# A change to a kernel

A Trainium2 kernel in Tile. Each change is traced through the code before it is run; then its result is given, and at the end why.

## The inputs

From the reference program:

~~~python
kernel_name = 'mk_adaln_ffn_d1_seqx_r2_033c92'
~~~

The reference program's inputs, by name, type and shape:

~~~text
x: float32 [32, 128, 2048]
condB_codebook: float32 [32]
L0_cond_weight: float32 [2048, 2048]
L0_cond_scale_log: float32 [2048, 16, 1]
L0_cond_lora_A: float32 [64, 2048]
L0_cond_lora_B: float32 [2048, 64]
L0_ffn_W_base: float32 [2048, 2048]
L0_ffn_b_base: float32 [2048]
L0_ffn_A_w: float32 [16, 2048]
L0_ffn_B_w: float32 [2048, 16]
L0_ffn_router_w: float32 [8, 2048]
L0_ffn_cores: float32 [8, 16, 16]
~~~

## The kernel

This version passes the check below. Parts that the changes do not touch are left out, as marked.

~~~python
from contextlib import ExitStack
import concourse.bass as bass
import concourse.tile as tile
from concourse import mybir
from concourse.bass import ts
from concourse.masks import make_identity
from concourse._compat import with_exitstack
F32 = mybir.dt.float32
BF16 = mybir.dt.bfloat16
U16 = mybir.dt.uint16
I32 = mybir.dt.int32
AF = mybir.ActivationFunctionType
ALU = mybir.AluOpType
AX = mybir.AxisListType
PSUM = bass.MemoryType.PSUM
DRAM = bass.MemoryType.DRAM
P = 128
BIG = 3.0e38
LORA_SCALE = 32.0 / 64.0
MIX_SCALE = 32.0 / 16.0
def quantizer_tables(nc, work, const, psum, cb):
    K = cb.shape[1]
    T = K - 1
    levels = K.bit_length() - 1
    assert K == 1 << levels
    top = work.tile([P, 1], F32, name="top")
    nc.vector.tensor_reduce(top, cb, AX.X, ALU.max, apply_absolute_value=True)
# ... lines 28 to 30 left out
    nc.vector.tensor_scalar(cb, cb, rtop, None, ALU.mult)
    t = work.tile([P, T], F32, name="t")
    nc.vector.tensor_tensor(t, cb[:, 0:T], cb[:, 1:K], ALU.add)
    nc.vector.tensor_scalar(t, t, 0.5, None, ALU.mult)
# ... lines 35 to 38 left out
    for d in range(levels):
        n = 1 << d
        first, apart = (K >> (d + 1)) - 1, K >> d
        node = t[:, first : first + (n - 1) * apart + 1 : apart]
        lo2 = work.tile([P, n, 2], F32, name=f"lo{d + 1}")
        hi2 = work.tile([P, n, 2], F32, name=f"hi{d + 1}")
        nc.vector.tensor_copy(lo2[:, :, 0], lo)
        nc.vector.tensor_tensor(lo2[:, :, 1], lo, node, ALU.max)
        nc.vector.tensor_tensor(hi2[:, :, 0], hi, node, ALU.min)
        nc.vector.tensor_copy(hi2[:, :, 1], hi)
        lo, hi = (a.rearrange("p n c -> p (n c)") for a in (lo2, hi2))
    before = work.tile([P, T, T], F32, name="before")
    nc.gpsimd.memset(before, 0.0)
    for m in range(1, T):
        nc.gpsimd.memset(before[:, m, 0:m], 1.0)
    place = work.tile([P, T], F32, name="place")
    nc.vector.tensor_reduce(place, before, AX.X, ALU.add)
    def inner(a, n):
        return a.unsqueeze(1).to_broadcast([P, n, a.shape[1]])
    def outer(a, n):
        return a.unsqueeze(2).to_broadcast([P, a.shape[1], n])
    less = work.tile([P, T, T], F32, name="less")
    nc.vector.tensor_tensor(less, inner(t, T), outer(t, T), ALU.is_equal)
    nc.vector.tensor_tensor(before, before, less, ALU.mult)
    nc.vector.tensor_tensor(less, inner(t, T), outer(t, T), ALU.is_lt)
    nc.vector.tensor_tensor(less, less, before, ALU.add)
    rank = work.tile([P, T], F32, name="rank")
    nc.vector.tensor_reduce(rank, less, AX.X, ALU.add)
    nc.vector.tensor_tensor(less, inner(rank, T), outer(place, T), ALU.is_equal)
    nc.vector.tensor_tensor(less, less, inner(t, T), ALU.mult)
    tsort = work.tile([P, T], F32, name="tsort")
    nc.vector.tensor_reduce(tsort, less, AX.X, ALU.add)
    leaf = work.tile([P, T, K], F32, name="leaf")
    below = work.tile([P, T, K], F32, name="below")
    nc.vector.tensor_tensor(leaf, outer(tsort, K), inner(lo, T), ALU.is_ge)
    nc.vector.tensor_tensor(below, outer(tsort, K), inner(hi, T), ALU.is_lt)
    nc.vector.tensor_tensor(leaf, leaf, below, ALU.mult)
    nc.vector.tensor_tensor(leaf, leaf, inner(cb, T), ALU.mult)
    step = psum.tile([P, T], F32, name="step")
    nc.vector.tensor_reduce(step, leaf, AX.X, ALU.add)
    neg_t = const.tile([P, T], F32, name="neg_t")
    nc.vector.tensor_scalar(neg_t, tsort, -1.0, 0.0, ALU.mult, ALU.add)
    return neg_t, step
def exp_exact(nc, work, out, x):
    shape = list(x.shape)
    v = nc.vector
    v.tensor_scalar(x, x, -87.0, 88.0, ALU.max, ALU.min)
    k = work.tile(shape, F32, name="exp_k")
    half = 1.5 * 2.0**23
    v.tensor_scalar(k, x, 1.44269504088896341, half, ALU.mult, ALU.add)
    v.tensor_scalar(k, k, half, None, ALU.subtract)
    r = work.tile(shape, F32, name="exp_r")
    v.scalar_tensor_tensor(r, k, -0.693359375, x, ALU.mult, ALU.add)
    v.scalar_tensor_tensor(r, k, 2.12194440e-4, r, ALU.mult, ALU.add)
    y = work.tile(shape, F32, name="exp_y")
    v.tensor_scalar(y, r, 1.9875691500e-4, None, ALU.mult)
    for c in (1.3981999507e-3, 8.3334519073e-3, 4.1665795894e-2, 1.6666665459e-1, 5.0000001201e-1):
        v.scalar_tensor_tensor(y, y, c, r, ALU.add, ALU.mult)
    v.tensor_tensor(y, y, r, ALU.mult)
    v.tensor_tensor(y, y, r, ALU.add)
    bits = work.tile(shape, I32, name="exp_bits")
    v.tensor_scalar(bits, k, 127.0, float(1 << 23), ALU.add, ALU.mult)
    v.scalar_tensor_tensor(out, y, 1.0, bits.bitcast(F32), ALU.add, ALU.mult)
@with_exitstack
def adaln_ffn_kernel(
    ctx: ExitStack,
    tc: tile.TileContext,
    xT: bass.AP,
    codebook: bass.AP,
    weight: bass.AP,
    scale_log: bass.AP,
    lora_A: bass.AP,
    lora_B: bass.AP,
    lora_BT: bass.AP,
    wbT: bass.AP,
    bias: bass.AP,
    raT: bass.AP,
    bwT: bass.AP,
    cores: bass.AP,
    outT: bass.AP,
):
# ... lines 120 to 128 stand in the diff
    NRA = raT.shape[2]
    Q = bwT.shape[0]
    E = NRA - Q
    K = codebook.shape[0]
    T = K - 1
    F = NM * P
    RP = 32
    TG = 1024
    HT = TG // 2
# ... lines 138 to 353 stand in the diff
    live = {}
    def load_x(tag, g, ih, th):
        x = xp.tile([P, HB, HT], F32, tag=tag, name=f"{tag}_{g}_{ih}{th}")
        for h in range(2):
            c = ts(h, HB // 2)
            nc.sync.dma_start(x[:, c], xTr[:, ts(2 * ih + h, HB // 2), ts(2 * g + th, HT)])
        live[tag] = x
# ... lines 361 to 367 stand in the diff
    def outer(out, in0, in1, piece):
        c = ts(piece, HB // 4)
        nc.vector.tensor_tensor(live[out][:, c], live[in0][:, c], live[in1][:, c], ALU.subtract)
    OPERAND = {1: "xA", 5: "xB", 6: "xC", 2: "xA", 3: "xB", 7: "xA", 4: "xC"}
    def inner(n, t):
        x = live[OPERAND[OUTER[n % 7]]]
        out = tp.tile([P, NK, QT], F32, tag=f"t{t}", name=f"t{t}_{n}")
        state["t", n, t] = out
        in0, in1 = {
            1: lambda: (blk(x, 0, 1), blk(x, 0, 0)),
            2: lambda: (blk(x, 1, 1), state["t", n, 1]),
            3: lambda: (blk(x, 1, 1), blk(x, 0, 1)),
            4: lambda: (state["t", n, 2], blk(x, 1, 0)),
        }[t]()
        nc.vector.tensor_tensor(out, in0, in1, ALU.subtract)
    def product(n):
        o, m = n // 7, INNER[n % 7]
        x = live[OPERAND[OUTER[o % 7]]]
        rhs = {1: (0, 0), 2: (1, 0), 3: (1, 1)}.get(m)
        rhs = blk(x, *rhs) if rhs else state["t", o, {4: 4, 5: 1, 6: 2, 7: 3}[m]]
        s = state["s", n]
        more = m in (2, 3)
        key = {1: "a", 2: "a", 6: "b", 5: "c", 3: "c", 7: "d", 4: "e"}[m]
        if not more:
            state["z", o, key] = ps_z.tile([P, NK, QT], F32, tag="z", name=f"z_{n}")
        z = state["z", o, key]
        per = 512 // QT
        for c in range(NK):
            for k in range(NK):
                nc.tensor.matmul(
                    z[:, c, :],
                    s[:, k, ts(c, P)],
                    rhs[:, k, :],
                    start=not more and k == 0 and c % per == 0,
                    stop=k == NK - 1 and c % per == per - 1,
                    skip_group_check=True,
                )
# ... lines 405 to 411 stand in the diff
        return state[t, o]
    def block(g, o, a, b, ps, how):
        kind = OUTER[o % 7]
        add = ALU.subtract if kind == 4 else ALU.add
        t = {1: "M1", 5: "M5", 6: "U2", 2: "M1", 3: "C12", 7: "U2", 4: "U2"}[kind]
        dst = blk(state[t, g], a, b)
        if kind in (1, 5):
            nc.scalar.copy(dst, ps) if how is None else how(dst)
        elif kind == 6:
            m1 = blk(state["M1", g], a, b)
            if how is None:
                nc.vector.tensor_tensor(dst, ps, m1, ALU.add)
            else:
                how(dst)
                nc.gpsimd.tensor_tensor(dst, dst, m1, ALU.add)
        elif how is None:
            nc.vector.tensor_tensor(dst, dst, ps, add)
        else:
            c = cp.tile([P, NK, QT], F32, tag="c", name=f"c_{o}_{a}{b}")
            how(c)
            nc.gpsimd.tensor_tensor(dst, dst, c, add)
    def after(n):
        o, m = n // 7, INNER[n % 7]
        g = o // 7
        z = {k: state.get(("z", o, k)) for k in "abcde"}
        if m == 1:
            if OUTER[o % 7] in (1, 5, 6):
                new({1: "M1", 5: "M5", 6: "U2"}[OUTER[o % 7]], g)
            nc.scalar.copy(temp("m1", o), z["a"])
        elif m == 6:
            nc.vector.tensor_tensor(temp("u2", o), z["b"], state["m1", o], ALU.add)
        elif m == 2:
            block(g, o, 0, 0, z["a"], None)
        elif m == 5:
            nc.scalar.copy(temp("m5", o), z["c"])
        elif m == 7:
            nc.vector.tensor_tensor(temp("u3", o), z["d"], state["u2", o], ALU.add)
            block(
                g, o, 1, 1, None,
                lambda d: nc.gpsimd.tensor_tensor(d, state["u3", o], state["m5", o], ALU.add),
            )
        elif m == 3:
            block(
                g, o, 0, 1, None,
                lambda d: nc.vector.tensor_tensor(d, z["c"], state["u2", o], ALU.add),
            )
        elif m == 4:
            block(
                g, o, 1, 0, None,
                lambda d: nc.vector.tensor_tensor(d, state["u3", o], z["e"], ALU.subtract),
            )
    def join(t, g, parts):
        u = state["U2", g]
        m5 = state["M5", g]
        out = new("C12", g) if t == "C12" else m5
        for a in range(2):
            for b in range(2):
                nc.gpsimd.tensor_tensor(blk(out, a, b), blk(u, a, b), blk(m5, a, b), ALU.add)
    def route(g, tag, ih, th):
        if (ih, th) == (0, 0):
            state["acc", g] = ps_m.tile([P, HT], F32, tag="m", name=f"acc_{g}")
        acc = state["acc", g]
        first, last = (ih == 0), (ih == 1)
        for c in range(HB):
            q = slice(RP * (2 * th + c % 2), RP * (2 * th + c % 2 + 1))
            nc.tensor.matmul(
                acc[q, :],
                rac[:, HB * ih + c, :],
                live[tag][:, c, :],
                start=first and c < 2,
                stop=last and c >= HB - 2,
                tile_position=(0, q.start),
                skip_group_check=True,
            )
    def route_out(g):
        accs = rp.tile([P, HT], F32, tag="accs", name=f"accs_{g}")
        nc.scalar.copy(accs, state["acc", g])
        state["accs", g] = accs
    def logits(g):
        ps = ps_m.tile([P, 4, 2, RP], F32, tag="m", name=f"ra_{g}")
        for j in range(4):
            nc.tensor.matmul(
                ps[:, j], state["accs", g][:, ts(j, P)], stack, start=True, stop=True
            )
        state["ra", g] = ps
    def softmax(g):
        ra = rp.tile([P, NSUB, NRA], F32, tag="ra", name=f"ra_sb_{g}")
        for h in range(2):
            nc.vector.tensor_copy(ra[:, 4 * h : 4 * h + 4, :], state["ra", g][:, :, h, 0:NRA])
        lg = ra[:, :, Q:NRA]
        stat = rp.tile([P, NSUB], F32, tag="stat", name=f"stat_{g}")
        nc.vector.tensor_reduce(stat, lg, AX.X, ALU.max)
        e = rp.tile([P, NSUB, E], F32, tag="e", name=f"e_{g}")
        nc.vector.tensor_tensor(e, lg, stat.unsqueeze(2).to_broadcast([P, NSUB, E]), ALU.subtract)
        nc.scalar.activation(e, e, AF.Exp)
        total = rp.tile([P, NSUB], F32, tag="total", name=f"total_{g}")
        nc.vector.tensor_reduce(total, e, AX.X, ALU.add)
        nc.vector.reciprocal(total, total)
        nc.vector.tensor_tensor(e, e, total.unsqueeze(2).to_broadcast([P, NSUB, E]), ALU.mult)
        z = rp.tile([P, NSUB, E, Q], F32, tag="zt", name=f"zt_{g}")
        for j in range(NSUB):
            nc.vector.tensor_tensor(
                z[:, j],
                e[:, j, :].unsqueeze(2).to_broadcast([P, E, Q]),
                ra[:, j, 0:Q].unsqueeze(1).to_broadcast([P, E, Q]),
                ALU.mult,
            )
        state["zt", g] = z.rearrange("p j e r -> p j (e r)")
    def flip(g, h):
        z = state["zt", g]
        ps = ps_m.tile([P, HT], F32, tag="m", name=f"zt_ps_{g}_{h}")
        for j in range(4):
            nc.tensor.transpose(ps[:, ts(j, P)], z[:, 4 * h + j, :], ident)
        nc.scalar.copy(z[:, 4 * h : 4 * h + 4, :].rearrange("p j c -> p (j c)"), ps)
    def mix(g, h):
        if h == 0:
            state["mx", g] = rp.tile([P, TG], F32, tag="mx", name=f"mx_{g}")
        ps = ps_m.tile([P, HT], F32, tag="m", name=f"mx_ps_{g}_{h}")
        zt = state["zt", g][:, 4 * h : 4 * h + 4, :].rearrange("p j c -> p (j c)")
        nc.tensor.matmul(ps, cores_sb.rearrange("p g q -> p (g q)"), zt, start=True, stop=True)
        nc.scalar.activation(
            state["mx", g][:, ts(h, HT)], ps, AF.Identity, bias=ones, scale=MIX_SCALE
        )
    def rest(t, g, ph, th, pair):
        out = state[t, g]
        c = slice(2 * pair, 2 * pair + 2)
        for d in range(2):
            ob = HB * ph + 2 * pair + d
            j = ob % 4
            ps = ps_m.tile([P, HT], F32, tag="m", name=f"r_{t}_{g}_{pair}{d}")
            nc.tensor.matmul(
                ps,
                bw_sb[RP * j : RP * j + Q + 1, ob // 4, :],
                state["mx", g][RP * j : RP * j + Q + 1, ts(th, HT)],
                start=True,
                stop=True,
            )
            state["r", d] = ps
        for d in range(2):
            o = out[:, 2 * pair + d, :]
            nc.vector.tensor_tensor(o, o, state["r", d], ALU.add)
        nc.gpsimd.tensor_tensor(out[:, c], out[:, c], state["xr", t, pair], ALU.add)
    def load_r(t, g, ph, th, pair):
        xr = xrp.tile([P, 2, HT], F32, tag="xr", name=f"xr_{t}_{g}_{pair}")
        nc.sync.dma_start(xr, xTr[:, HB * ph + 2 * pair : HB * ph + 2 * pair + 2, ts(2 * g + th, HT)])
        state["xr", t, pair] = xr
    def store(t, g, ph, th, pair):
        c = HB * ph + 2 * pair
        nc.sync.dma_start(outr[:, c : c + 2, ts(2 * g + th, HT)], state[t, g][:, 2 * pair : 2 * pair + 2])
    early, late = {}, {}
    def at(where, n, f, *args):
        where.setdefault(n, []).append((f, args))
    at(early, 0, lambda g: (route(g, "xA", 0, 0), route(g, "xB", 0, 1)))
    at(early, 1, lambda g: load_x("xC", g, 1, 1))
    at(early, 4, lambda g: route(g, "xC", 1, 1))
    at(early, 8, lambda g: load_x("xA", g, 1, 0))
    at(early, 11, lambda g: route(g, "xA", 1, 0))
    at(early, 15, lambda g: load_x("xB", g, 1, 1))
    at(early, 29, lambda g: load_x("xA", g, 0, 1))
    at(early, 43, lambda g: g + 1 < NG and (load_x("xA", g + 1, 0, 0), load_x("xB", g + 1, 0, 1)))
    for i in range(4):
        at(late, 1 + i, lambda g, i: outer("xB", "xB", "xA", i), i)
        at(late, 8 + i, lambda g, i: outer("xC", "xC", "xB", i), i)
        at(late, 22 + i, lambda g, i: outer("xC", "xC", "xA", i), i)
        at(late, 30 + i, lambda g, i: outer("xA", "xB", "xA", i), i)
    at(late, 11, route_out)
    at(late, 12, logits)
    at(late, 12, softmax)
    at(late, 15, lambda g: (flip(g, 0), flip(g, 1)))
    at(late, 17, lambda g: (mix(g, 0), mix(g, 1)))
    at(late, 22, lambda g: join("C12", g, None))
    at(late, 43, lambda g: join("C22", g, None))
    for t, n, ph, th in (("M1", 29, 0, 0), ("C12", 36, 0, 1), ("M5", 44, 1, 1), ("U2", 50, 1, 0)):
        for pair in range(4):
# ... lines 586 to 599 stand in the diff
                f(g, *args)
    for n in range(total + 8):
        do(early, n)
        o, j = n // 7, n % 7
# ... lines 604 to 609 stand in the diff
            if j == 2:
                inner(o, 4)
            if j in (5, 6) and o + 1 < total // 7:
                inner(o + 1, j - 4)
        if n + 3 < total and n < total:
            load_s(n + 3)
        if 1 <= n <= total:
            after(n - 1)
def _layouts(
    x, condB_codebook, L0_cond_weight, L0_cond_scale_log, L0_cond_lora_A, L0_cond_lora_B,
    L0_ffn_W_base, L0_ffn_b_base, L0_ffn_A_w, L0_ffn_B_w, L0_ffn_router_w, L0_ffn_cores,
):
# ... lines 622 to 628 stand in the diff
        "codebook": a["condB_codebook"],
        "weight": a["L0_cond_weight"].reshape(nm, P, ns, P).transpose(2, 1, 0, 3),
        "scale_log": a["L0_cond_scale_log"].reshape(nm, P, ns).transpose(1, 2, 0),
# ... lines 632 to 638 stand in the diff
        "cores": a["L0_ffn_cores"].reshape(-1, a["L0_ffn_cores"].shape[2]),
    }
def kernel(**inputs):
    import numpy as np
    import concourse.bacc as bacc
    from concourse.bass_utils import run_bass_kernel_spmd
    shape = np.asarray(inputs["x"]).shape
    nc = bacc.Bacc("TRN2", target_bir_lowering=False, num_devices=1)
    arrays, args = {}, []
    for name, v in _layouts(**inputs).items():
        v = np.ascontiguousarray(v)
        arrays[f"in_{name}"] = v
        args.append(
            nc.dram_tensor(f"in_{name}", v.shape, mybir.dt.from_np(v.dtype), kind="ExternalInput").ap()
        )
    n, d = shape[0] * shape[1], shape[2]
    args.append(nc.dram_tensor("outT", (d, n), F32, kind="ExternalOutput").ap())
    with tile.TileContext(nc) as tc:
        adaln_ffn_kernel(tc, *args)
    r = run_bass_kernel_spmd(nc, [arrays], core_ids=[0])
    return np.ascontiguousarray(r.results[0]["outT"].T).reshape(shape)
~~~

## The check

Each version is built for the chip and then run in the instruction-level simulator with its race detector on. The run must end, and the outputs must be finite and agree with the reference within bounds. A version can fail by a data race, a semaphore race, a deadlock, NaN or inf, wrong values, a read of memory that it has not written, or a refusal by the build. The simulator fills memory that was never written with NaN and refuses most reads of bytes that still belong to an earlier tile. Tile gives a tile its slot at its first write; tiles of one tag take their slots in the order in which the code first writes them, while other ready work may be reordered; a deadlock over slots is found when the kernel is built. The race detector takes semaphore waits and drains, with what follows from them, as order. Queue order serves between TensorE's matmuls and transposes, except in the row-tile case below; on another engine it does not order a compute instruction's write after an earlier compute instruction's read, whatever the distance. It also counts as data races, when nothing orders them, two engines on one PSUM bank and 32-partition quadrant, reads included; two matmuls from different row tiles of one tiling mode into one bank and quadrant; and two Pool instructions in which different Q7 cores both read or both write the same 16 partitions, the cores being counted from each operand's start partition. A wait on an engine's compute instruction covers its earlier compute instructions. Most reads of SBUF or PSUM bytes last written under another tensor's name are refused, padding included.

## Change 1, to the kernel above

~~~diff
--- before.py
+++ after.py
@@ -120,9 +120,10 @@
     nc = tc.nc
     D, N = xT.shape
     NS, _, NM, _ = weight.shape
-    NQ = wbT.shape[0]
+    NB = wbT.shape[0]
     OQ = wbT.shape[3]
-    O = NQ * OQ
+    O = NB * OQ
+    BC = OQ // 4
     NOB = O // P
     NI = D // P
     R = lora_A.shape[0]
@@ -138,216 +139,373 @@
     QT = TG // 4
     NG = N // TG
     NSUB = TG // P
+    OUTER = [1, 5, 6, 2, 3, 7, 4]
+    INNER = [1, 6, 2, 5, 7, 3, 4]
+    slot = {m: i for i, m in enumerate(OUTER)}
+    place = {m: i for i, m in enumerate((1, 2, 4, 5, 6, 3, 7))}
+    NK = NS // 4
+    HB = NK * 2
+    strip = [j * NK + k for k in range(NK) for j in range(4)]
     const = ctx.enter_context(tc.tile_pool(name="const", bufs=1))
     dram = ctx.enter_context(tc.tile_pool(name="dram", bufs=1, space=DRAM))
     rac = const.tile([P, NS, RP], F32, name="rac")
     nc.gpsimd.memset(rac, 0.0)
-    wc_dram = [dram.tile([P, NS, OQ], F32, name=f"wc_dram{oq}") for oq in range(NQ)]
+    cb = const.tile([P, K], F32, name="cb")
+    ident = const.tile([P, P], F32, name="ident")
+    ones = const.tile([P, 1], F32, name="ones")
+    stack = const.tile([P, 2, RP], F32, name="stack")
+    cores_sb = const.tile([P, 4, RP], F32, name="cores_sb")
+    bw_sb = const.tile([P, NOB // 4, P], F32, name="bw_sb")
+    def constants():
+        make_identity(nc, ident)
+        nc.gpsimd.memset(cores_sb, 0.0)
+        nc.gpsimd.tensor_copy(ones, ident[:, Q : Q + 1])
+        for j in range(1, 4):
+            nc.gpsimd.tensor_tensor(ones, ones, ident[:, RP * j + Q : RP * j + Q + 1], ALU.add)
+        for h in range(2):
+            nc.gpsimd.tensor_tensor(
+                stack[:, h], ident[:, 64 * h : 64 * h + RP], ident[:, 64 * h + RP : 64 * h + 64], ALU.add
+            )
+        for j in range(4):
+            nc.sync.dma_start(cores_sb[:, j, 0:Q], cores)
+            for rows, what in ((slice(RP * j, RP * j + Q), bwT), (slice(RP * j + Q, RP * j + Q + 1), bias)):
+                nc.sync.dma_start(bw_sb[rows], what.rearrange("q (n j p) -> q j n p", j=4, p=P)[:, j])
+    wc_dram = [dram.tile([P, 4, NB, 4, BC], F32, name=f"wc_dram{g}") for g in range(NK)]
+    s_dram = dram.tile([7, 7, P, NK, OQ], F32, name="s_dram")
+    UP = {1: 0, 2: 1, 7: 2, 4: 3}
+    MORE = {5: 0, 6: 1, 3: 2}
+    PAIRS = [(1, 2), (7, 4), (5, 6), (3,)]
+    cols = {}
+    def columns(g, b, up, more):
+        cols[g, b] = {
+            "up": up.rearrange("p (j b a c) -> p j b a c", j=4, b=2, a=2),
+            "more": more.rearrange("p (j b a c) -> p j b a c", j=3, b=2, a=2),
+        }
+    def fetch(g, b):
+        for j in range(4):
+            ih, col = j // 2, j % 2
+            nc.sync.dma_start(
+                cols[g, b]["up"][:, ih::2, col],
+                wc_dram[g][:, j, b].rearrange("p (h a) c -> p h a c", a=2),
+            )
+    def outer_w(v, g, b):
+        up, more = cols[g, b]["up"], cols[g, b]["more"]
+        def t(out, in0, in1, op):
+            out, in0, in1 = (x.rearrange("p b a c -> p (b a c)") for x in (out, in0, in1))
+            v.tensor_tensor(out, in0, in1, op)
+        t(more[:, 0], up[:, 2], up[:, 3], ALU.add)
+        t(more[:, 1], more[:, 0], up[:, 0], ALU.subtract)
+        t(up[:, 2], up[:, 0], up[:, 2], ALU.subtract)
+        t(more[:, 2], up[:, 1], more[:, 1], ALU.subtract)
+    def inner_w(v, z, w11, w21, w12, w22):
+        v.tensor_tensor(z[:, :, 0], w21, w22, ALU.add)
+        v.tensor_tensor(z[:, :, 1], z[:, :, 0], w11, ALU.subtract)
+        v.tensor_tensor(z[:, :, 3], w11, w21, ALU.subtract)
+        v.tensor_tensor(z[:, :, 2], w12, z[:, :, 1], ALU.subtract)
+    def some(g, b, ms):
+        which, at = ("up", UP) if ms[0] in UP else ("more", MORE)
+        return cols[g, b][which][:, at[ms[0]] : at[ms[0]] + len(ms)]
+    def inner_some(v, g, b, ms, z):
+        z = z.rearrange("p (o m c) -> p o m c", o=2, m=4)
+        y = some(g, b, ms)
+        inner_w(v, z[:, 0 : len(ms)], *(y[:, :, c, a] for c in range(2) for a in range(2)))
+        cols[g, b][ms] = z
+    def put(g, b, ms):
+        c = ts(b, BC)
+        y, z = some(g, b, ms), cols[g, b][ms]
+        step = slot[ms[-1]] - slot[ms[0]] or 1
+        to = s_dram[slot[ms[0]] : slot[ms[-1]] + 1 : step].rearrange("k m p g o -> p k m g o")
+        for n in range(len(ms)):
+            nc.sync.dma_start(to[:, n, 1:3, g, c], y[:, n, 1])
+            nc.sync.dma_start(to[:, n, 3:7, g, c], z[:, n])
+        nc.sync.dma_start(to[:, :, 0, g, c], y[:, :, 0, 0])
     with ExitStack() as sa:
         sa.enter_context(tc.manual_schedule())
-        big = sa.enter_context(tc.tile_pool(name="big", bufs=NQ))
+        big = sa.enter_context(tc.tile_pool(name="big", bufs=1))
+        wcp = sa.enter_context(tc.tile_pool(name="wcp", bufs=2))
+        wpool = sa.enter_context(tc.tile_pool(name="wpool", bufs=2))
         psum_t = sa.enter_context(tc.tile_pool(name="psum_t", bufs=1, space=PSUM))
         psum_d = sa.enter_context(tc.tile_pool(name="psum_d", bufs=1, space=PSUM))
-        psum_m = sa.enter_context(tc.tile_pool(name="psum_m", bufs=3, space=PSUM))
+        psum_m = sa.enter_context(tc.tile_pool(name="psum_m", bufs=2, space=PSUM))
         ca = sa.enter_context(tc.tile_pool(name="ca", bufs=1))
         scale = ca.tile([P, NS, NM], F32, name="scale")
         rscale = ca.tile([P, NS, NM], F32, name="rscale")
-        wpool = sa.enter_context(tc.tile_pool(name="wpool", bufs=2))
-        lora_BT_sb = ca.tile([R, NM, P], F32, name="lora_BT_sb")
+        lora_BT_sb = ca.tile([2 * R, NM // 2, P], F32, name="lora_BT_sb")
+        zp = sa.enter_context(tc.tile_pool(name="zp", bufs=2))
         strips = {}
-        def load(s):
-            w = wpool.tile([P, NM, P], F32, tag="w", name=f"w_{s}")
+        def load(i):
+            s = strip[i]
+            w = wpool.tile([P, NM, P], F32, tag="w", name=f"w_{i}")
             nc.sync.dma_start(w, weight[s])
-            la = wpool.tile([R, P], F32, tag="la", name=f"la_{s}", bufs=3)
-            nc.sync.dma_start(la, lora_A[:, ts(s, P)])
-            strips[s] = {"w": w, "la": la}
+            la = wpool.tile([2 * R, P], F32, tag="la", name=f"la_{i}", bufs=3)
+            for h in range(2):
+                nc.sync.dma_start(la[h * R : h * R + R], lora_A[:, ts(s, P)])
+            strips[i] = {"w": w, "la": la}
         with tc.tile_pool(name="tables", bufs=1) as tables:
             log = tables.tile([P, NS * NM], F32, name="log")
             nc.scalar.dma_start(log, scale_log.rearrange("p s m -> p (s m)"))
-            nc.scalar.dma_start(lora_BT_sb, lora_BT.rearrange("r (m p) -> r m p", p=P))
-            cb = const.tile([P, K], F32, name="cb")
+            for h in range(2):
+                nc.scalar.dma_start(
+                    lora_BT_sb[h * R : h * R + R], lora_BT.rearrange("r (m h p) -> r h m p", h=2, p=P)[:, h]
+                )
             nc.sync.dma_start(cb, codebook.partition_broadcast(P))
             load(0)
             load(1)
             exp_exact(nc, tables, scale.rearrange("p s m -> p (s m)"), log)
             nc.vector.reciprocal(rscale, scale)
             neg_t, step = quantizer_tables(nc, tables, const, psum_t, cb)
+        mpool = sa.enter_context(tc.tile_pool(name="mpool", bufs=2))
+        ypool = sa.enter_context(tc.tile_pool(name="ypool", bufs=1))
         apool = sa.enter_context(tc.tile_pool(name="apool", bufs=3))
-        mpool = sa.enter_context(tc.tile_pool(name="mpool", bufs=2))
         spool = sa.enter_context(tc.tile_pool(name="spool", bufs=2))
-        lora_B_sb = ca.tile([P, NM, R], F32, name="lora_B_sb")
+        cl = sa.enter_context(tc.tile_pool(name="cl", bufs=1))
+        lora_B_sb = zp.tile([P, NM, R], F32, tag="z", name="lora_B_sb")
         nc.sync.dma_start(lora_B_sb, lora_B.rearrange("(m p) r -> p m r", p=P))
-        ra_sb = ca.tile([P, NM, NRA], F32, name="ra_sb")
-        nc.sync.dma_start(ra_sb, raT)
         wb = []
-        for oq in range(NQ):
-            b = big.tile([P, NM, OQ], F32, tag="big", name=f"wb_{oq}")
+        for b in range(NB - 1):
+            t = big.tile([P, NM, OQ], F32, name=f"wb_{b}")
             for h in range(2):
                 m = ts(h, NM // 2)
-                (nc.sync if h == 0 else nc.scalar).dma_start(b[:, m, :], wbT[oq][:, m, :])
-            wb.append(b)
-        def delta(s):
-            d = psum_d.tile([P, NM, P], F32, tag="d", name=f"d_{s}")
+                (nc.sync if h == 0 else nc.scalar).dma_start(t[:, m, :], wbT[b][:, m, :])
+            wb.append(t)
+        ra_sb = cl.tile([P, NM, NRA], F32, name="ra_sb")
+        nc.sync.dma_start(ra_sb, raT)
+        NC = 4
+        CM = NM // NC
+        pieces = []
+        def load_piece():
+            c = len(pieces) % NC
+            t = wcp.tile([P, CM, OQ], F32, tag="wbp", name=f"wbp_{len(pieces)}")
+            nc.sync.dma_start(t, wbT[NB - 1][:, ts(c, CM), :])
+            pieces.append(t)
+        load_piece()
+        load_piece()
+        taken = iter(range(NC * (NS + 1)))
+        def delta(i):
+            d = psum_d.tile([P, NM, P], F32, tag="d", name=f"d_{i}")
             for m in range(NM):
+                h, n = m % 2, m // 2
+                rows = slice(h * R, h * R + R)
                 nc.tensor.matmul(
-                    d[:, m, :], lora_BT_sb[:, m, :], strips[s]["la"], start=True, stop=True
+                    d[:, h * (NM // 2) + n, :], lora_BT_sb[rows, n, :], strips[i]["la"][rows],
+                    start=True, stop=True,
                 )
-            strips[s]["d"] = d
-        def normalize(s):
-            w = strips[s]["w"]
-            a = apool.tile([P, NM, P], F32, tag="a", name=f"a_{s}")
+            strips[i]["d"] = d
+        def normalize(i):
+            w = strips[i]["w"]
+            a = apool.tile([P, NM, P], F32, tag="a", name=f"a_{i}")
             nc.gpsimd.tensor_copy(a.rearrange("p m i -> p (m i)"), cb[:, 0:1].to_broadcast([P, F]))
-            strips[s]["a"] = a
+            strips[i]["a"] = a
             nc.vector.scalar_tensor_tensor(
-                w, strips[s]["d"], LORA_SCALE, w, ALU.mult, ALU.add
+                w.rearrange("p (n h) i -> p h n i", h=2),
+                strips[i]["d"].rearrange("p (h n) i -> p h n i", h=2),
+                LORA_SCALE,
+                w.rearrange("p (n h) i -> p h n i", h=2),
+                ALU.mult,
+                ALU.add,
             )
             nc.gpsimd.tensor_tensor(
-                w, w, rscale[:, s, :].unsqueeze(2).to_broadcast([P, NM, P]), ALU.mult
-            )
-        def quantize(s, at):
-            q = strips[s]["w"].rearrange("p m i -> p (m i)")
-            a = strips[s]["a"].rearrange("p m i -> p (m i)")
+                w, w, rscale[:, strip[i], :].unsqueeze(2).to_broadcast([P, NM, P]), ALU.mult
+            )
+        def quantize(i, at):
+            q = strips[i]["w"].rearrange("p m i -> p (m i)")
+            a = strips[i]["a"].rearrange("p m i -> p (m i)")
             for r in range(T):
-                above = mpool.tile([P, F], BF16, tag="above", name=f"above_{s}_{r}")
+                above = mpool.tile([P, F], BF16, tag="above", name=f"above_{i}_{r}")
                 nc.scalar.activation(above, q, AF.Relu, bias=neg_t[:, r : r + 1])
                 nc.vector.copy_predicated(
                     a, above.bitcast(U16), step[:, r : r + 1].to_broadcast([P, F])
                 )
                 for do in at.get(r, []):
                     do()
-        def straight_through(s):
-            w, a = strips[s]["w"], strips[s]["a"]
-            nc.gpsimd.tensor_tensor(a, a, w, ALU.subtract)
-            nc.gpsimd.tensor_tensor(a, a, w, ALU.add)
-            nc.gpsimd.tensor_tensor(
-                a, a, scale[:, s, :].unsqueeze(2).to_broadcast([P, NM, P]), ALU.mult
-            )
-        lora_c = ca.tile([R, O + NRA], F32, name="lora_c")
-        def columns(oq):
-            return slice(oq * OQ, (oq + 1) * OQ) if oq < NQ else slice(O, O + NRA)
-        def rhs(oq, m):
-            return wb[oq][:, m, :] if oq < NQ else ra_sb[:, m, :]
-        def lora_columns(oq):
-            c = columns(oq)
-            n = c.stop - c.start
-            ps = psum_m.tile([P, OQ], F32, tag="m", name=f"lc_{oq}")
+        def straight_through(i):
+            for h in range(2):
+                m = ts(h, NM // 2)
+                w, a = strips[i]["w"][:, m, :], strips[i]["a"][:, m, :]
+                sc = scale[:, strip[i], m].unsqueeze(2).to_broadcast([P, NM // 2, P])
+                v = nc.vector if i == NS - 1 and h == 0 else nc.gpsimd
+                v.tensor_tensor(a, a, w, ALU.subtract)
+                v.tensor_tensor(a, a, w, ALU.add)
+                v.tensor_tensor(a, a, sc, ALU.mult)
+        lora_c = cl.tile([2 * R, NB // 2, OQ], F32, name="lora_c")
+        lora_r = cl.tile([R, NRA], F32, name="lora_r")
+        def lora_columns(pair):
+            ps = psum_m.tile([P, OQ], F32, tag="m", name=f"lc_{pair}")
+            for m in range(NM):
+                if 2 * pair + 1 == NB - 1 and m % CM == 0:
+                    piece = pieces[next(taken)]
+                for h in range(2):
+                    b = 2 * pair + h
+                    nc.tensor.matmul(
+                        ps[h * R : h * R + R],
+                        lora_B_sb[:, m, :],
+                        wb[b][:, m, :] if b < NB - 1 else piece[:, m % CM, :],
+                        start=m == 0,
+                        stop=m == NM - 1,
+                        tile_position=(0, h * R),
+                        skip_group_check=True,
+                    )
+                if 2 * pair + 1 == NB - 1 and m % CM == CM - 1:
+                    load_piece()
+            nc.scalar.mul(lora_c[:, pair, :], ps, LORA_SCALE)
+        def lora_router():
+            ps = psum_m.tile([P, OQ], F32, tag="m", name="lc_r")
             for m in range(NM):
                 nc.tensor.matmul(
-                    ps[:R, :n], lora_B_sb[:, m, :], rhs(oq, m), start=(m == 0), stop=(m == NM - 1)
+                    ps[:R, :NRA], lora_B_sb[:, m, :], ra_sb[:, m, :], start=(m == 0), stop=(m == NM - 1)
                 )
-            nc.scalar.mul(lora_c[:, c], ps[:R, :n], LORA_SCALE)
-        def multiply(s, oq):
-            c = columns(oq)
-            n = c.stop - c.start
-            ps = psum_m.tile([P, OQ], F32, tag="m", name=f"m_{s}_{oq}")
+            nc.scalar.mul(lora_r, ps[:R, :NRA], LORA_SCALE)
+        def low_rank(i, b, ps):
+            rows = slice(b % 2 * R, b % 2 * R + R)
+            nc.tensor.matmul(ps, strips[i]["la"][rows], lora_c[rows, b // 2, :], start=False, stop=True)
+        def multiply(i, b):
+            ps = psum_m.tile([P, OQ], F32, tag="m", name=f"m_{i}_{b}")
+            for m in range(NM):
+                nc.tensor.matmul(ps, strips[i]["a"][:, m, :], wb[b][:, m, :], start=(m == 0), stop=False)
+            low_rank(i, b, ps)
+            strips[i][b] = ps
+        def multiply_piece(i):
+            n = next(taken)
+            c, piece = n % NC, pieces[n]
+            b = NB - 1
+            if c == 0:
+                strips[i][b] = psum_m.tile([P, OQ], F32, tag="m3", name=f"m_{i}_{b}", bufs=1)
+            ps = strips[i][b]
+            for m in range(CM):
+                nc.tensor.matmul(
+                    ps, strips[i]["a"][:, CM * c + m, :], piece[:, m, :], start=c == 0 and m == 0, stop=False
+                )
+            if c == NC - 1:
+                low_rank(i, b, ps)
+            if len(pieces) < NC * (NS + 1):
+                load_piece()
+        def multiply_router(i):
+            ps = psum_m.tile([P, OQ], F32, tag="m", name=f"m_{i}_r")
             for m in range(NM):
                 nc.tensor.matmul(
-                    ps[:, :n], strips[s]["a"][:, m, :], rhs(oq, m), start=(m == 0), stop=False
+                    ps[:, :NRA], strips[i]["a"][:, m, :], ra_sb[:, m, :], start=(m == 0), stop=False
                 )
-            nc.tensor.matmul(ps[:, :n], strips[s]["la"], lora_c[:, c], start=False, stop=True)
-            strips[s][oq] = ps
-        def keep(s, oq):
-            ps = strips[s][oq]
-            if oq == NQ:
-                nc.scalar.copy(rac[:, s, 0:NRA], ps[:, :NRA])
-                return
-            out = spool.tile([P, OQ], F32, tag="out", name=f"out_{s}_{oq}")
-            nc.scalar.copy(out, ps)
-            nc.sync.dma_start(wc_dram[oq][:, s, :], out)
-        order = [NQ] + list(range(NQ))
+            nc.tensor.matmul(ps[:, :NRA], strips[i]["la"][:R], lora_r, start=False, stop=True)
+            strips[i]["r"] = ps
+        def keep(i, b):
+            out = spool.tile([P, 4, BC], F32, tag="out", name=f"out_{i}_{b}")
+            nc.scalar.copy(out.rearrange("p q c -> p (q c)"), strips[i][b])
+            (nc.scalar if i == NS - 1 else nc.sync).dma_start(wc_dram[i // 4][:, i % 4, b], out)
+        def keep_router(i):
+            nc.scalar.copy(rac[:, strip[i], 0:NRA], strips[i]["r"][:, :NRA])
+        first = {}
+        def first_fetch(h):
+            g = NK - 1
+            t = ypool.tile([P, 2048], F32, tag="up", name=f"first_{h}")
+            z = ypool.tile([P, 1536], F32, tag="more", name=f"first_z_{h}")
+            first[h] = (
+                t[:, 0:1024].rearrange("p (b a k c) -> p b a k c", b=2, a=2, k=2),
+                z[:, 0:1024].rearrange("p (o m c) -> p o m c", o=1, m=4),
+            )
+            for col in range(2):
+                for a in range(2):
+                    nc.sync.dma_start(first[h][0][:, col, a], wc_dram[g][:, col, ts(h, 2), a])
+        def first_make(h):
+            y, z = first[h]
+            y = y.rearrange("p b a k c -> p b a (k c)")
+            inner_w(nc.gpsimd, z, *(y[:, c : c + 1, a] for c in range(2) for a in range(2)))
+        def first_put(h):
+            y, z = first[h]
+            y = y.rearrange("p b a k c -> p b a (k c)")
+            c = ts(h, 2 * BC)
+            to = s_dram[slot[1]].rearrange("m p g o -> p m g o")
+            nc.sync.dma_start(to[:, 0, NK - 1, c], y[:, 0, 0])
+            nc.sync.dma_start(to[:, 1:3, NK - 1, c], y[:, 1])
+            nc.sync.dma_start(to[:, 3:7, NK - 1, c], z[:, 0])
+        made = {5: [(0, 0)], 6: [(0, 1)], 7: [(0, 2)], 8: [(0, 3)], 9: [(1, 0)], 10: [(1, 1)],
+                11: [(1, 2)], 12: [(1, 3)], 13: [(2, 0), (2, 1)], 14: [(2, 2), (2, 3)]}
         delta(0)
         normalize(0)
-        for s in range(NS):
+        constants()
+        for i in range(NS):
             at = {}
             def behind(r, f, *args):
                 at.setdefault(r, []).append(lambda: f(*args))
-            if s + 1 < NS:
-                if s > 0:
-                    load(s + 1)
-                delta(s + 1)
-                behind(14, normalize, s + 1)
-            if s > 0:
-                for k, oq in enumerate(order):
-                    behind(6 * k, multiply, s - 1, oq)
-                    if k < NQ:
-                        behind(min(6 * k + 13, T - 1), keep, s - 1, oq)
-                if s > 1:
-                    behind(6, keep, s - 2, order[NQ])
-            elif s == 0:
-                for k in range(NQ + 1):
-                    behind(26 + k, lora_columns, k)
-            quantize(s, at)
-            straight_through(s)
-        keep(NS - 2, order[NQ])
-        for oq in order:
-            multiply(NS - 1, oq)
-            keep(NS - 1, oq)
-    OUTER = [1, 5, 6, 2, 3, 7, 4]
-    INNER = [1, 6, 2, 5, 7, 3, 4]
-    slot = {m: i for i, m in enumerate(OUTER)}
-    SPARE = len(OUTER)
-    NK = NS // 4
-    HB = NK * 2
-    s_dram = dram.tile([7, 7, P, NK, OQ], F32, name="s_dram")
-    with ExitStack() as sc:
-        sc.enter_context(tc.manual_schedule())
-        yp = sc.enter_context(tc.tile_pool(name="yp", bufs=1))
-        zp = sc.enter_context(tc.tile_pool(name="zp", bufs=1))
-        queues = [nc.sync, nc.scalar]
-        for g in range(NK):
-            y = yp.tile([P, 8, 2, 2, OQ], F32, tag="y", name=f"y_{g}")
-            for n, (k, ph, ih) in enumerate(
-                [(slot[4], 1, 1), (SPARE, 1, 0), (slot[1], 0, 0), (slot[2], 0, 1)]
-            ):
-                for b in range(2):
-                    s = (2 * ih + b) * NK + g
-                    for a in range(2):
-                        queues[(a + b) % 2].dma_start(y[:, k, b, a, :], wc_dram[2 * ph + a][:, s, :])
-            flat = y.rearrange("p k b a o -> p k (b a o)")
-            def w(m):
-                return flat[:, SPARE if m == 0 else slot[m], :]
-            nc.vector.tensor_tensor(w(5), w(0), w(4), ALU.add)
-            nc.vector.tensor_tensor(w(6), w(5), w(1), ALU.subtract)
-            nc.gpsimd.tensor_tensor(w(7), w(1), w(0), ALU.subtract)
-            nc.vector.tensor_tensor(w(3), w(2), w(6), ALU.subtract)
-            w11, w21, w12, w22 = (y[:, 0:7, b, a, :] for b in range(2) for a in range(2))
-            z = {m: zp.tile([P, 7, OQ], F32, tag=f"z{m}", name=f"z{m}_{g}") for m in (5, 6, 7, 3)}
-            nc.vector.tensor_tensor(z[5], w21, w22, ALU.add)
-            nc.vector.tensor_tensor(z[6], z[5], w11, ALU.subtract)
-            nc.gpsimd.tensor_tensor(z[7], w11, w21, ALU.subtract)
-            nc.vector.tensor_tensor(z[3], w12, z[6], ALU.subtract)
-            z |= {1: w11, 2: w12, 4: w22}
-            for n, m in enumerate((1, 2, 4, 5, 6, 3, 7)):
-                for k in range(7):
-                    queues[(n + k) % 2].dma_start(s_dram[k, m - 1, :, g, :], z[m][:, k, :])
+            if i + 1 < NS:
+                if i > 0:
+                    load(i + 1)
+                delta(i + 1)
+                behind(14, normalize, i + 1)
+            if i == 0:
+                behind(24, lora_columns, 0)
+                behind(27, lora_columns, 1)
+                behind(29, lora_router)
+            else:
+                if i > 1:
+                    behind(2, keep, i - 2, NB - 1)
+                    behind(3, keep_router, i - 2)
+                for r, b in ((3, 0), (4, 1), (14, 2)):
+                    behind(r, multiply_piece, i - 1)
+                    behind(r, multiply, i - 1, b)
+                behind(13, keep, i - 1, 0)
+                behind(20, keep, i - 1, 1)
+                behind(21, multiply_piece, i - 1)
+                behind(21, multiply_router, i - 1)
+                behind(27, keep, i - 1, 2)
+            for n, (g, b) in enumerate(made.get(i, [])):
+                step_of = (15, 16, 20, 21, 23, 25, 28) if len(made[i]) == 1 else (
+                    (3, 4, 7, 8, 9, 11, 13) if n == 0 else (16, 17, 20, 21, 23, 25, 28)
+                )
+                def begin(g, b):
+                    columns(
+                        g, b,
+                        ypool.tile([P, 2048], F32, tag="up", name=f"up_{g}_{b}"),
+                        ypool.tile([P, 1536], F32, tag="more", name=f"more_{g}_{b}"),
+                    )
+                    fetch(g, b)
+                def inner_pair(g, b, ms):
+                    z = zp.tile([P, 1024], F32, tag="z", name=f"z_{g}_{b}_{ms[0]}")
+                    inner_some(nc.gpsimd, g, b, ms, z)
+                behind(0 if n == 0 else 15, begin, g, b)
+                r = step_of
+                behind(r[0], outer_w, nc.gpsimd, g, b)
+                behind(r[1], inner_pair, g, b, PAIRS[0])
+                behind(r[1], inner_pair, g, b, PAIRS[1])
+                behind(r[2], put, g, b, PAIRS[0])
+                behind(r[3], put, g, b, PAIRS[1])
+                behind(r[4], inner_pair, g, b, PAIRS[2])
+                behind(r[4], inner_pair, g, b, PAIRS[3])
+                behind(r[5], put, g, b, PAIRS[2])
+                behind(r[6], put, g, b, PAIRS[3])
+            if i == NS - 1:
+                for h in range(2):
+                    behind(8 * h, first_fetch, h)
+                    behind(8 * h + 4, first_make, h)
+                    behind(8 * h + 7, first_put, h)
+            quantize(i, at)
+            straight_through(i)
+        last = NS - 1
+        keep(last - 1, NB - 1)
+        keep_router(last - 1)
+        for b in range(NB - 1):
+            multiply_piece(last)
+            multiply(last, b)
+            keep(last, b)
+        multiply_piece(last)
+        multiply_router(last)
+        keep(last, NB - 1)
+        keep_router(last)
     ctx.enter_context(tc.manual_schedule())
-    cbp = ctx.enter_context(tc.tile_pool(name="cbp", bufs=1))
-    xp = ctx.enter_context(tc.tile_pool(name="xp", bufs=1))
-    tp = ctx.enter_context(tc.tile_pool(name="tp", bufs=1))
-    stp = ctx.enter_context(tc.tile_pool(name="stp", bufs=3))
-    mp = ctx.enter_context(tc.tile_pool(name="mp", bufs=1))
-    up = ctx.enter_context(tc.tile_pool(name="up", bufs=1))
-    cp = ctx.enter_context(tc.tile_pool(name="cp", bufs=3))
-    xrp = ctx.enter_context(tc.tile_pool(name="xrp", bufs=2))
-    rp = ctx.enter_context(tc.tile_pool(name="rp", bufs=1))
-    ps_z = ctx.enter_context(tc.tile_pool(name="ps_z", bufs=3, space=PSUM))
-    ps_m = ctx.enter_context(tc.tile_pool(name="ps_m", bufs=2, space=PSUM))
-    ident = cbp.tile([P, P], F32, name="ident")
-    make_identity(nc, ident)
-    ones = cbp.tile([P, 1], F32, name="ones")
-    nc.vector.tensor_reduce(ones, ident[:, Q : P : RP], AX.X, ALU.add)
-    stack = cbp.tile([P, 2, RP], F32, name="stack")
-    for h in range(2):
-        nc.vector.tensor_tensor(
-            stack[:, h], ident[:, 64 * h : 64 * h + RP], ident[:, 64 * h + RP : 64 * h + 64], ALU.add
-        )
-    cores_sb = cbp.tile([P, 4, RP], F32, name="cores_sb")
-    nc.gpsimd.memset(cores_sb, 0.0)
-    bw_sb = cbp.tile([P, NOB // 4, P], F32, name="bw_sb")
-    for j in range(4):
-        nc.scalar.dma_start(cores_sb[:, j, 0:Q], cores)
-        for rows, what in ((slice(RP * j, RP * j + Q), bwT), (slice(RP * j + Q, RP * j + Q + 1), bias)):
-            nc.scalar.dma_start(bw_sb[rows], what.rearrange("q (n j p) -> q j n p", j=4, p=P)[:, j])
+    def pool(name, bufs=1, **kwargs):
+        return ctx.enter_context(tc.tile_pool(name=name, bufs=bufs, reuse_waits="tile", **kwargs))
+    xp = pool("xp")
+    stp = pool("stp", 3)
+    tp = pool("tp")
+    mp1 = pool("mp1")
+    rp = pool("rp")
+    mp = pool("mp")
+    cp = pool("cp", 3)
+    mp2 = pool("mp2")
+    up = pool("up")
+    xrp = pool("xrp", 2)
+    ps_z = pool("ps_z", 3, space=PSUM)
+    ps_m = pool("ps_m", 2, space=PSUM)
+    home = {"M1": mp1, "M5": mp, "U2": mp, "C12": mp2}
     xTr = xT.rearrange("(c p) t -> p c t", p=P)
     outr = outT.rearrange("(c p) t -> p c t", p=P)
     state = {}
@@ -361,7 +519,7 @@
     def load_s(n):
         k, m = OUTER[n // 7 % 7], INNER[n % 7]
         s = stp.tile([P, NK, OQ], F32, tag="s", name=f"s_{n}")
-        nc.sync.dma_start(s, s_dram[slot[k], m - 1])
+        nc.sync.dma_start(s, s_dram[slot[k], place[m]])
         state["s", n] = s
     def blk(x, a, b):
         return x[:, a * NK : (a + 1) * NK, b * QT : (b + 1) * QT]
@@ -405,7 +563,7 @@
     def bufs(g):
         return {t: state.get((t, g)) for t in ("M1", "M5", "U2", "C12")}
     def new(t, g):
-        state[t, g] = mp.tile([P, HB, HT], F32, tag=t, name=f"{t}_{g}")
+        state[t, g] = home[t].tile([P, HB, HT], F32, tag=t, name=f"{t}_{g}")
         return state[t, g]
     def temp(t, o):
         state[t, o] = up.tile([P, NK, QT], F32, tag=t, name=f"{t}_{o}")
@@ -586,14 +744,37 @@
             at(late, n + pair - 1, lambda g, *a: load_r(a[0], g, *a[1:]), t, ph, th, pair)
             at(late, n + pair, lambda g, *a: rest(a[0], g, *a[1:]), t, ph, th, pair)
             at(late, n + pair + 2, lambda g, *a: store(a[0], g, *a[1:]), t, ph, th, pair)
+    def last_fetch(b, t):
+        buf = home[t].tile([P, 4096], F32, tag=t, name=f"last_{b}")
+        columns(NK - 1, b, buf[:, 0:2048], buf[:, 2048:3584])
+        fetch(NK - 1, b)
+    def last_make(b):
+        v, g = nc.vector, NK - 1
+        outer_w(v, g, b)
+        for pair in (((5, 6), (2, 7)), ((3,), (4,))):
+            for ms in pair:
+                inner_some(v, g, b, ms, cp.tile([P, 1024], F32, tag="c", name=f"lz_{b}_{ms[0]}"))
+            for ms in pair:
+                put(g, b, ms)
     NP = 49
     total = NP * NG
     load_x("xA", 0, 0, 0)
     load_x("xB", 0, 0, 1)
-    for n in range(3):
+    last_fetch(0, "U2")
+    last_make(0)
+    for n in range(2):
         load_s(n)
+    last_fetch(1, "M5")
+    last_make(1)
+    load_s(2)
+    last_fetch(2, "C12")
     for t in (1, 2):
         inner(0, t)
+    begun = {
+        0: [lambda: last_make(2)],
+        1: [lambda: last_fetch(3, "U2")],
+        2: [lambda: last_make(3)],
+    }
     def do(where, n):
         for g in range(NG):
             for f, args in where.get(n - NP * g, []):
@@ -604,6 +785,8 @@
         if n < total:
             product(n)
         do(late, n)
+        for f in begun.get(n, []):
+            f()
         if o < total // 7:
             if j == 0:
                 inner(o, 3)
@@ -622,7 +805,7 @@
     import numpy as np
     a = {k: np.asarray(v) for k, v in locals().items() if k != "np"}
     O, D = a["L0_cond_weight"].shape
-    nm, ns, oq = O // P, D // P, 512
+    nm, ns, nb = O // P, D // P, 4
     ra = np.concatenate([a["L0_ffn_A_w"], a["L0_ffn_router_w"]], axis=0)
     return {
         "xT": a["x"].reshape(-1, D).T,
@@ -632,7 +815,7 @@
         "lora_A": a["L0_cond_lora_A"],
         "lora_B": a["L0_cond_lora_B"],
         "lora_BT": a["L0_cond_lora_B"].T,
-        "wbT": a["L0_ffn_W_base"].T.reshape(nm, P, -1, oq).transpose(2, 1, 0, 3),
+        "wbT": a["L0_ffn_W_base"].T.reshape(nm, P, 4, nb, -1).transpose(3, 1, 0, 2, 4).reshape(nb, P, nm, -1),
         "bias": a["L0_ffn_b_base"].reshape(1, -1),
         "raT": ra.T.reshape(nm, P, -1).transpose(1, 0, 2),
         "bwT": a["L0_ffn_B_w"].T,
~~~

### Trace

1. Hunks in order.
 - NQ becomes NB, and BC = OQ // 4 is new.
 - The weight stage gains constants, seven-by-seven Strassen helpers, `wc_dram[g]` and a reordered `s_dram`. It also gains pools `wcp`, `zp`, `ypool` and `cl`, and row-packed LoRA tiles.
 - `quantize` now carries work behind each r. The separate `sc` stage is gone.
 - Main pools use `reuse_waits="tile"`, and M1/M5/U2/C12 move to `home`.
 - `load_s` uses `place`. `last_fetch` and `last_make` finish group 3 around the first products.
 - `wbT` gets a new host layout.

2. Sizes. `made` with g up to 2 plus group NK-1 gives NK = 4, NS = 16. OQ = 512, NM = 16, NB = 4, BC = 128. LORA_SCALE = 32/64 gives R = 64. The old `behind(26 + k, ...)` with k up to 4 implies T at least 31, so r = 29 is executed.

3. Does `big` with bufs=1 and no tag make three live `wb` tiles share one slot? The untouched `lo2 = work.tile(..., name=f"lo{d + 1}")` would have the same trouble, since level d+1 writes while reading level d. The old `dram` pool with bufs=1 also held four live `wc_dram` tiles. Distinct names therefore give distinct slots, so no deadlock arises.

4. SBUF in the weight stage, in bytes.
 - const: 2048+128+512+32+256+512+2048+128 = 5664.
 - big 98304, wcp 16384, wpool 17920, ca 6144, zp 8192.
 - mpool 8192, ypool 14336, apool 24576, spool 4096, cl 5728.
 - The total is 209536, against about 208 KiB. The Trainium skill's SBUF page gives about 208 KiB usable, so this fits by about 3300.
 - The main stage: xp 49152, stp 24576, tp 16384, mp1 16384, rp 11328, mp 32768, cp 12288, mp2 16384, up 16384 (taking four temps), xrp 8192, const 5664, in total 209520. It fits too.

5. PSUM. The step tile takes 1 bank, d 8 KiB = 4, tag m 2, m3 1, in total 8. The main stage has 3 × 2 + 2 = 8.

6. Row tiles in `delta`: rows 0-63 (h=0) write `d[:, 0..7]`, two banks; rows 64-127 (h=1) write `d[:, 8..15]`, the other two. No bank is shared between row tiles. Odd m = 2n+1 takes the h=1 half of `"r (m h p) -> r h m p"`, and `normalize` reads w as `(n h)` and d as `(h n)`, so m agrees. Only one input of that VectorE instruction is in PSUM.

7. `low_rank` on rows 64-127 adds after full 128-row matmuls: a different tiling mode, not two row tiles of one mode. Slot 1 of tag m later takes the router's `la[:R]` on rows 0-63. Between them stands `keep(i-1, 1)` at r=20, whose read the r=21 tenant must wait for.

8. `lora_columns`: h=0 writes partitions 0-63, h=1 writes 64-127, each with `start=m == 0`. The skill's PSUM page says a first matmul clears only the quadrants it writes, so neither clears the other's bits. `lora_c[rows, b // 2]` matches b = 2*pair + h, and both operands of `low_rank` start on the same partition.

9. Pieces. Two are preloaded. `lora_columns(1)` takes 0..3 and loads 2..5. Each strip before the last takes four (r=3, 4, 14, 21) and loads two ahead; the last takes its four after the loop. The last index is 4 + 64 - 1 = 67, matching `NC * (NS + 1)` = 68. Piece n+2 is loaded after the readers of n are issued, so two slots suffice.

10. Tag m at a middle trip i=7: m_6_0 takes slot 0 at r=3 and m_6_1 slot 1 at r=4. keep 0 is at 13, m_6_2 at 14, keep 1 at 20, router at 21, keep 2 at 27. At i=8, `keep_router(6)` stands at r=3, queued before the r=4 tenant. m3 is kept at r=2, ahead of r=3. After the loop, strip 14's remainders are kept first. No cycle.

11. Other slots: `load(i+1)` reuses w_{i-1}, finished by `straight_through(i-1)`. la has three slots, and la_{i+1} replaces la_{i-2}, last read in trip i-1. a_{i+1} at r=14 replaces a_{i-2}, also last read in trip i-1. All readers are issued earlier.

12. Does any fetch precede its `keep`? i=5 fetches (0,0), and `keep(3,0)` ran at i=4, r=13. i=8 fetches (0,3), and `keep(3,3)` ran at i=5, r=2. i=13 fetches (2,1), kept at i=12, r=20. i=14 fetches (2,3), kept at i=13, r=2. `first_fetch(1)` at i=15, r=8 needs strip 13 block 3, kept at r=2. No block is read early.

13. ypool has one slot per tag. In i=13 the first set's last put is at r=13 and the second begins at 15. first_put(0) at r=7 precedes first_fetch(1) at 8. zp alternates two z tiles, with both puts before the next pair.

14. Values. `strip` gives i = 4k + j, s = j*NK + k, so `wc_dram[i // 4][:, i % 4]` is group k, part j = 2*ih + col. `up[:, ih::2, col]` puts ph=0 at ih and ph=1 at ih+2: entries W11, W12, W21, W22. `outer_w` forms 5 = W21+W22, 6 = 5-W11, 7 = W11-W21, 3 = W12-6, as the removed code did. `inner_w` writes 5, 6, 3, 7 into z indices 0..3, and `place` maps them to 3, 4, 5, 6. y's b=1 gives 2 and 4 at places 1 and 2.

15. Slots for puts: (1,2) is 0:4:3, (7,4) is 5:7:1, (5,6) is 1:3, (3,) is 4:5, (2,7) is 3:6:2. All match. The host layout makes column q*512 + b*128 + c, so `ts(b, BC)` inside quarter q is right.

16. Group 3: `first_put` writes outer 1 for all four blocks (two halves of 256 columns), and `last_make` writes 5, 6, 2, 7, 3, 4. `load_s(0..6)` needs only outer 1. `load_s(7)` is issued at n=4, after `last_make(3)` at n=2. Every byte of `s_dram` has a writer before its read.

17. Tag reuse: `last_fetch(3, "U2")` at n=1 follows the puts of block 0. M5 is first renewed in `after(7)`, U2 in `after(14)`, and C12 at late 22. Four c tiles per `last_make` in three slots wait only on issued puts.

18. Constants: GpSimd touches SBUF only; `ones` adds columns 16, 48, 80, 112, as the old reduce did. The `cores_sb` memset precedes its DMAs. All these Pool operands start at partition 0.

19. Does `reuse_waits="tile"` leave old bytes unguarded? Its builder code is not printed. The name says waits per earlier tile, and every earlier reader is issued before.

20. Weighing: no certain fault appears. The riskiest new access is `load_s(7)` reading `s_dram` slot 1, closed by `2: [lambda: last_make(3)]`. The residual doubt is the pool option and the narrow space. The forecast is a pass.

Verdict before the run: it passes the check (chance of passing: 79 in 100).

### Result

The version was refused by the build.

~~~text
AssertionError: scalar_tensor_tensor: in1 lowers to [[2048, 128], [128, 2], [256, 8], [1, 128]], which has 3 free dimensions of more than one element; the compiler back end takes at most two besides the partition dimension (contiguous dimensions merge: slice or rearrange the operand so that they do, or issue one scalar_tensor_tensor per outer index) (the compiler back end: "ScalarTensorTensor instruction requires 2D or 3D inputs")
  line 840, in kernel: adaln_ffn_kernel(tc, *args)
  line 423, in adaln_ffn_kernel: normalize(0)
  line 299, in normalize: nc.vector.scalar_tensor_tensor(
~~~

## Trying a fix

The build refuses the `scalar_tensor_tensor` that `normalize(0)` issues: `in1` has three free dimensions and two is the limit. Change 1 set this off by viewing `w` through `"p (n h) i -> p h n i"`. With 16 blocks of 128 elements, `h` steps 128 with count 2, `n` steps 256 with count 8, and `i` steps 1 with count 128. These are the printed `[128, 2], [256, 8], [1, 128]`; the first pair is the partition. The steps do not merge, and the output has the same view. The `d` view stays contiguous and merges. The repair tried here keeps `d`'s two halves on separate banks and still pairs odd blocks of `w` with the second half. One instruction per `h`, in `normalize`, does so without altering `delta`.

~~~diff
--- before.py
+++ after.py
@@ -297,12 +297,14 @@
             nc.gpsimd.tensor_copy(a.rearrange("p m i -> p (m i)"), cb[:, 0:1].to_broadcast([P, F]))
             strips[i]["a"] = a
-            nc.vector.scalar_tensor_tensor(
-                w.rearrange("p (n h) i -> p h n i", h=2),
-                strips[i]["d"].rearrange("p (h n) i -> p h n i", h=2),
-                LORA_SCALE,
-                w.rearrange("p (n h) i -> p h n i", h=2),
-                ALU.mult,
-                ALU.add,
-            )
+            for h in range(2):
+                wh = w.rearrange("p (n h) i -> p h n i", h=2)[:, h]
+                nc.vector.scalar_tensor_tensor(
+                    wh,
+                    strips[i]["d"][:, ts(h, NM // 2), :],
+                    LORA_SCALE,
+                    wh,
+                    ALU.mult,
+                    ALU.add,
+                )
             nc.gpsimd.tensor_tensor(
                 w, w, rscale[:, strip[i], :].unsqueeze(2).to_broadcast([P, NM, P]), ALU.mult
~~~

Each half of `w` now lowers to two free dimensions, 8 blocks at step 256 and 128 elements at step 1, and the `d` half is contiguous. The two instructions together cover every block once, with the same pairing, and add no tile. The `inner_w` operands have at most two free dimensions. The main risk is a fault hidden behind this early refusal, such as SBUF space, with about 3300 bytes spare, or the pools with `reuse_waits="tile"`. A pass is likelier. Chance of passing: 77 in 100.

The patched version passed the check.

The run confirms that the dimension count of the `scalar_tensor_tensor` in `normalize` was the only refusal; the patched version was not run on a chip. The patch cures the fault: the two halves compute what the refused instruction was to compute. It gives up the single VectorE instruction per strip and no other part of the change. `delta`'s split by row half and bank stays as the change set it.

## Why change 1 failed

The rule that decides is the one stated in the message: a `scalar_tensor_tensor` operand may keep at most two free dimensions after contiguous ones merge, a limit that the builder takes from the compiler back end. Before the change the call passed plain `w` and `strips[s]["d"]`, both contiguous, so each operand merged to one free dimension and the limit was never near.

On a chip. The build refuses this version, so no program exists and nothing reaches a chip.

The trace in hindsight. Step 6 states nothing false but stopped short. It met the two views, checked that "m agrees", added "Only one input of that VectorE instruction is in PSUM", and moved on. The order of values and the memory of the operands were tested; the number of dimensions that the `w` view keeps was not. The removed call passed plain `w, strips[s]["d"]`, so the new four-dimensional operand was visible as new. The limit itself is the message's.

Step 1's "`quantize` now carries work behind each r" is not right: `quantize(s, at)` already ran such work before the change, and the new version has none behind r=1. Step 4's total for the main stage is a slip: its eleven terms add to 209504, not 209520, and its conclusion that the stage fits stands. Step 20's "no certain fault appears" was false, since the operand in step 6 was a certain refusal. Its remaining doubts, the pool option and the narrow space, did not bear out: the patched version passed with both unchanged.

To carry over. When a change hands `scalar_tensor_tensor` a rearranged or sliced view, write out its [step, count] pairs and merge the contiguous ones: the builder takes at most two free dimensions besides the partition for this instruction.
